# Output-projection residual accumulation in the attention phase: PSUM evacuation and add into x_res moved from the Scalar and GpSimd engines to the Vector engine

A Trainium2 kernel in raw Bass, reviewed for correctness before it was run.

## The reference

~~~python
import numpy as np
import jax
import jax.numpy as jnp
def _softmax(x, axis=-1):
    return jax.nn.softmax(x, axis=axis)
def _gelu(x):
    return jax.nn.gelu(x, approximate=True)
def _silu(x):
    return jax.nn.silu(x)
def _sigmoid(x):
    return jax.nn.sigmoid(x)
def _layernorm(x, axis=-1, eps=1e-05):
    m = jnp.mean(x, axis=axis, keepdims=True)
    v = jnp.var(x, axis=axis, keepdims=True)
    return (x - m) / jnp.sqrt(v + eps)
def _scatter_add(tgt, idx, src, axis=0):
    return tgt.at[idx].add(src)
def _segment_sum(src, seg, n):
    return jax.ops.segment_sum(src, seg, n)
kernel_name = 'mk_decoder_preln_d1_seqx_r4_ada215'
def setup_inputs(seed: int=0):
    np.random.seed(seed)
    _w = jnp.asarray
    def _rec_inputs():
        import jax
        import jax.numpy as jnp
        _rk = jax.random.key(seed)
        x = -0.000125 + 0.9999 * jax.random.normal(jax.random.fold_in(_rk, 1), (4, 512, 512), jnp.float32)
        _lenS = 512 - jax.random.randint(jax.random.fold_in(_rk, 7), (4,), 0, max(1, 512 // 4) + 1, jnp.int32)
        _lenS2 = 64 - jax.random.randint(jax.random.fold_in(_rk, 8), (4,), 0, max(1, 64 // 4) + 1, jnp.int32)
        _ctx_2048P = jax.random.normal(jax.random.fold_in(_rk, 11), (4, 16, 512), jnp.float32)
        _ctx_2048c = jax.random.dirichlet(jax.random.fold_in(_rk, 511), 0.3 * jnp.ones((16,), jnp.float32), (4, 64))
        _ctx_2048t = jnp.einsum('bsk,bkd->bsd', _ctx_2048c, _ctx_2048P)
        _ctx_2048t = _ctx_2048t * jax.lax.rsqrt(jnp.mean(jnp.square(_ctx_2048t)) + 1e-12) * 0.953939
        ctx_2048 = -0.000514642 + 1.00011 * (_ctx_2048t + 0.3 * jax.random.normal(jax.random.fold_in(_rk, 611), (4, 64, 512), jnp.float32))
        _validS = jnp.arange(512)[None, :] < _lenS[:, None]
        _validS2 = jnp.arange(64)[None, :] < _lenS2[:, None]
        _causal = jnp.tril(jnp.ones((512, 512), dtype=bool))
        mask_BxS2_bk0 = jnp.logical_not(jnp.broadcast_to(_validS2[:, :], (4, 64)))
        return (x, ctx_2048, mask_BxS2_bk0)
    x, ctx_2048, mask_BxS2_bk0 = _rec_inputs()
    def _L0_attn_setup():
        import jax, jax.numpy as jnp
        import numpy as np
        HQ, HKV, HD = (32, 8, 64)
        G = HQ // HKV
        SCALE = HD ** (-0.5)
        def _rope(x, offset=0):
            B, L, H, hd = x.shape
            inv = 1.0 / 10000.0 ** (jnp.arange(0, hd, 2, dtype=jnp.float32) / hd)
            pos = jnp.arange(offset, offset + L, dtype=jnp.float32)
            f = pos[:, None] * inv[None, :]
            c = jnp.cos(f)[None, :, None, :]
            s = jnp.sin(f)[None, :, None, :]
            x1, x2 = (x[..., 0::2], x[..., 1::2])
            out = jnp.stack([x1 * c - x2 * s, x1 * s + x2 * c], axis=-1)
            return out.reshape(x.shape)
        key = jax.random.key(seed)
        ks = jax.random.split(key, 5)
        B, L, D = (2, 512, 512)
        w = 0.02
        return {'x': jax.random.normal(ks[0], (B, L, D), dtype=jnp.float32), 'Wq': jax.random.normal(ks[1], (HQ * HD, D), dtype=jnp.float32) * w, 'Wk': jax.random.normal(ks[2], (HKV * HD, D), dtype=jnp.float32) * w, 'Wv': jax.random.normal(ks[3], (HKV * HD, D), dtype=jnp.float32) * w, 'Wo': jax.random.normal(ks[4], (D, HQ * HD), dtype=jnp.float32) * w}
    _L0_attn_all = _L0_attn_setup()
    _L0_attn_in = {k: v for k, v in _L0_attn_all.items() if k in ('Wq', 'Wk', 'Wv', 'Wo')}
    del _L0_attn_all
    def _L0_xattn_setup():
        import jax, jax.numpy as jnp
        import numpy as np
        key = jax.random.key(seed)
        k1, k2, k3 = jax.random.split(key, 3)
        B, S, D, M = (8, 512, 512, 128)
        hidden_states = jax.random.normal(k1, (B, S, D), dtype=jnp.float32)
        memory_tokens = jax.random.normal(k2, (B, M, D), dtype=jnp.float32)
        memory_mask = jax.random.randint(k3, (B, M), 0, 2).astype(jnp.bool_)
        return {'hidden_states': hidden_states, 'memory_tokens': memory_tokens, 'memory_mask': memory_mask}
    _L0_xattn_all = _L0_xattn_setup()
    _L0_xattn_in = {k: v for k, v in _L0_xattn_all.items() if k in ()}
    del _L0_xattn_all
    def _L0_ffn_setup():
        import jax, jax.numpy as jnp
        import numpy as np
        ALPHA = 1.702
        LIMIT = 7.0
        TOP_K = 2
        E, H, I = (8, 512, 512)
        B, S = (2, 512)
        key = jax.random.key(seed)
        ks = jax.random.split(key, 7)
        return {'hidden_states': jax.random.normal(ks[0], (B, S, H), dtype=jnp.float32), 'router_weight': jax.random.normal(ks[1], (E, H), dtype=jnp.float32) * 0.02, 'router_bias': jax.random.normal(ks[2], (E,), dtype=jnp.float32) * 0.02, 'gate_up_proj': jax.random.normal(ks[3], (E, H, 2 * I), dtype=jnp.float32) * 0.02, 'gate_up_proj_bias': jax.random.normal(ks[4], (E, 2 * I), dtype=jnp.float32) * 0.02, 'down_proj': jax.random.normal(ks[5], (E, I, H), dtype=jnp.float32) * 0.02, 'down_proj_bias': jax.random.normal(ks[6], (E, H), dtype=jnp.float32) * 0.02}
    _L0_ffn_all = _L0_ffn_setup()
    _L0_ffn_in = {k: v for k, v in _L0_ffn_all.items() if k in ('router_weight', 'router_bias', 'gate_up_proj', 'gate_up_proj_bias', 'down_proj', 'down_proj_bias')}
    del _L0_ffn_all
    return {'x': x, 'ctx_2048': ctx_2048, 'mask_BxS2_bk0': mask_BxS2_bk0, 'L0_attn_Wq': _L0_attn_in['Wq'], 'L0_attn_Wk': _L0_attn_in['Wk'], 'L0_attn_Wv': _L0_attn_in['Wv'], 'L0_attn_Wo': _L0_attn_in['Wo'], 'L0_ffn_router_weight': _L0_ffn_in['router_weight'], 'L0_ffn_router_bias': _L0_ffn_in['router_bias'], 'L0_ffn_gate_up_proj': _L0_ffn_in['gate_up_proj'], 'L0_ffn_gate_up_proj_bias': _L0_ffn_in['gate_up_proj_bias'], 'L0_ffn_down_proj': _L0_ffn_in['down_proj'], 'L0_ffn_down_proj_bias': _L0_ffn_in['down_proj_bias']}
def reference(x, ctx_2048, mask_BxS2_bk0, L0_attn_Wq, L0_attn_Wk, L0_attn_Wv, L0_attn_Wo, L0_ffn_router_weight, L0_ffn_router_bias, L0_ffn_gate_up_proj, L0_ffn_gate_up_proj_bias, L0_ffn_down_proj, L0_ffn_down_proj_bias):
    import jax
    import jax.numpy as jnp
    def _L0_attn_ref(x, Wq, Wk, Wv, Wo):
        import jax, jax.numpy as jnp
        import numpy as np
        HQ, HKV, HD = (32, 8, 64)
        G = HQ // HKV
        SCALE = HD ** (-0.5)
        def _rope(x, offset=0):
            B, L, H, hd = x.shape
            inv = 1.0 / 10000.0 ** (jnp.arange(0, hd, 2, dtype=jnp.float32) / hd)
            pos = jnp.arange(offset, offset + L, dtype=jnp.float32)
            f = pos[:, None] * inv[None, :]
            c = jnp.cos(f)[None, :, None, :]
            s = jnp.sin(f)[None, :, None, :]
            x1, x2 = (x[..., 0::2], x[..., 1::2])
            out = jnp.stack([x1 * c - x2 * s, x1 * s + x2 * c], axis=-1)
            return out.reshape(x.shape)
        B, L, D = x.shape
        q = (x @ Wq.T).reshape(B, L, HQ, HD)
        k = (x @ Wk.T).reshape(B, L, HKV, HD)
        v = (x @ Wv.T).reshape(B, L, HKV, HD)
        q = _rope(q)
        k = _rope(k)
        qh = q.transpose(0, 2, 1, 3).reshape(B, HKV, G, L, HD)
        kh = k.transpose(0, 2, 1, 3)
        vh = v.transpose(0, 2, 1, 3)
        attn = jnp.einsum('bkgqd,bkld->bkgql', qh, kh) * SCALE
        causal = jnp.arange(L)[:, None] >= jnp.arange(L)[None, :]
        attn = jnp.where(causal[None, None, None], attn, -jnp.inf)
        p = jax.nn.softmax(attn, axis=-1)
        out = jnp.einsum('bkgql,bkld->bkgqd', p, vh)
        out = out.reshape(B, HQ, L, HD).transpose(0, 2, 1, 3).reshape(B, L, HQ * HD)
        return out @ Wo.T
    def _L0_xattn_ref(hidden_states, memory_tokens, memory_mask):
        import jax, jax.numpy as jnp
        import numpy as np
        B, S, D = hidden_states.shape
        scale = 1.0 / jnp.sqrt(jnp.asarray(D, hidden_states.dtype))
        scores = jnp.einsum('bsd,bmd->bsm', hidden_states, memory_tokens) * scale
        neg_inf = jnp.asarray(-1e+30, scores.dtype)
        scores = jnp.where(memory_mask[:, None, :], scores, neg_inf)
        attn = jax.nn.softmax(scores, axis=-1)
        readout = jnp.einsum('bsm,bmd->bsd', attn, memory_tokens)
        valid_b = jnp.any(memory_mask, axis=-1)
        out = jnp.where(valid_b[:, None, None], readout, jnp.zeros_like(readout))
        return out
    def _L0_ffn_ref(hidden_states, router_weight, router_bias, gate_up_proj, gate_up_proj_bias, down_proj, down_proj_bias):
        import jax, jax.numpy as jnp
        import numpy as np
        ALPHA = 1.702
        LIMIT = 7.0
        TOP_K = 2
        E, H, I = (8, 512, 512)
        B, S = (2, 512)
        bsz, seq_len, hidden = hidden_states.shape
        h = hidden_states.reshape(-1, hidden)
        T = h.shape[0]
        logits = h @ router_weight.T + router_bias
        top_vals, top_idx = jax.lax.top_k(logits, TOP_K)
        top_w = jax.nn.softmax(top_vals, axis=-1)
        scores = jnp.zeros_like(logits).at[jnp.arange(T)[:, None], top_idx].set(top_w)
        gate_up = jnp.einsum('th,ehj->etj', h, gate_up_proj) + gate_up_proj_bias[:, None, :]
        gate = gate_up[..., ::2]
        up = gate_up[..., 1::2]
        gate = jnp.minimum(gate, LIMIT)
        up = jnp.clip(up, -LIMIT, LIMIT)
        glu = gate * jax.nn.sigmoid(gate * ALPHA)
        act = (up + 1.0) * glu
        expert_out = jnp.einsum('eti,eih->eth', act, down_proj) + down_proj_bias[:, None, :]
        out = jnp.einsum('te,eth->th', scores, expert_out)
        return out.reshape(bsz, seq_len, hidden)
    x = x + _L0_attn_ref(_layernorm(x, axis=-1), L0_attn_Wq, L0_attn_Wk, L0_attn_Wv, L0_attn_Wo)
    x = x + _L0_xattn_ref(_layernorm(x, axis=-1), ctx_2048, mask_BxS2_bk0)
    x = x + _L0_ffn_ref(_layernorm(x, axis=-1), L0_ffn_router_weight, L0_ffn_router_bias, L0_ffn_gate_up_proj, L0_ffn_gate_up_proj_bias, L0_ffn_down_proj, L0_ffn_down_proj_bias)
    return x
_drawn_inputs = setup_inputs
def setup_inputs(seed=0):
    import zlib
    import numpy as np
    out = dict(_drawn_inputs(seed))
    spreads = {}
    factors = {'L0_attn_Wq': 5.91,
     'L0_attn_Wk': 5.687,
     'L0_ffn_router_bias': 4.413,
     'L0_ffn_gate_up_proj_bias': 8.0,
     'L0_ffn_down_proj_bias': 4.883}
    for name, (base, spread) in spreads.items():
        noise = np.random.default_rng([zlib.crc32(name.encode()), seed]).standard_normal(out[name].shape)
        drawn = base * np.exp(spread * noise) if base else spread * noise
        out[name] = jnp.asarray(drawn.astype(out[name].dtype))
    for name, factor in factors.items():
        out[name] = (out[name] * factor).astype(out[name].dtype)
    return out
~~~

## The kernel before

This version passed the check below.

Parts that the change does not touch are left out, as marked.

~~~python
from contextlib import ExitStack
import numpy as np
import concourse.bass as bass
from concourse import mybir
F32 = mybir.dt.float32
F32R = mybir.dt.float32r
U32 = mybir.dt.uint32
U8 = mybir.dt.uint8
I32 = mybir.dt.int32
BF16 = mybir.dt.bfloat16
ALU = mybir.AluOpType
ACT = mybir.ActivationFunctionType
AX = mybir.AxisListType
P = 128
B, L, D = 4, 512, 512
T = B * L
TT = T // P
DC = D // P
HQ, HKV, HD = 32, 8, 64
G = HQ // HKV
QB = L // P
MEM = 64
E, I = 8, 512
IB = I // P
EPS = 1e-5
NEG = -3.0e38
MASKED = -1e30
M_SCALE = float(np.float32(1.0) / np.sqrt(np.float32(D)))
ALPHA, LIMIT = 1.702, 7.0
GROUPS = HKV
HEADS = B * G
PASSES = ((0, 0), (0, 1), (1, 0))
TILE = 256
NT = 2 * T // TILE + E - 1
REGIONS = E * T // TILE + NT
ROW = D + E
H_BUFS = 4
P_AT = [0, P, 3 * P, 6 * P]
P_LEN = 10 * P
PT_ZERO = 4 * P
PT_AT = [0, 5 * P, 9 * P, 8 * P]
PT_LEN = 12 * P
UNITS = [[(0, 0), (0, 1), (0, 2), (0, 3)], [(1, 1), (1, 2), (1, 3), (3, 3)], [(2, 2), (2, 3)]]
UNIT_PT = [0, PT_AT[1], PT_AT[2]]
# ... lines 45 to 49 left out
def ln_stats(nc, dve, s, norms):
    for pre, t, src, stats, mv, var_eps in norms:
        nc.vector.bn_stats(stats[:, t % 2, :], src).then_inc(s[pre + "stat_done"], 1)
    for pre, t, src, stats, mv, var_eps in norms:
        dve.wait_ge(s[pre + "stat_done"], t + 1)
        wait(dve, s[pre + "norm_done"], t - 1)
        nc.vector.bn_aggr(mv[:, t % 2, :], stats[:, t % 2, :]).then_inc(s[pre + "aggr_done"], 1)
    for pre, t, src, stats, mv, var_eps in norms:
        k = t % 2
        dve.wait_ge(s[pre + "aggr_done"], t + 1)
        nc.vector.tensor_scalar(var_eps[:, k, 0:1], mv[:, k, 1:2], EPS, None, ALU.add).then_inc(s[pre + "eps_done"], 1)
        nc.vector.tensor_scalar(var_eps[:, k, 1:2], mv[:, k, 0:1], -1.0, None, ALU.mult).then_inc(s[pre + "eps_done"], 1)
def ln_norm(nc, pool, s, pre, t, src, dst, var_eps, half, rstd):
    k = t % 2
    pool.wait_ge(s[pre + "eps_done"], 2 * t + 2)
    nc.gpsimd.tensor_tensor(rstd[:, k:k + 1], var_eps[:, k, 0:1], half[:, :], ALU.pow).then_inc(s[pre + "rstd_done"], 1)
    pool.wait_ge(s[pre + "rstd_done"], t + 1)
    nc.gpsimd.tensor_scalar(dst, src, var_eps[:, k, 1:2], rstd[:, k:k + 1], ALU.add, ALU.mult).then_inc(s[pre + "norm_done"], 1)
def decoder_layer(nc, x, ctx, ctx_cols, mem_mask, wqkv, wo_rows, router_cols, router_b, gu_w, gu_b, down_w, down_b,
                  cos_t, sin_t, causal_t, ident_t, iota_t, out):
    stack = ExitStack()
    with stack:
        def sb(name, shape, dt=F32):
            return stack.enter_context(nc.sbuf_tensor(name, shape, dt))
        def sem(name):
            return stack.enter_context(nc.semaphore(name))
# ... lines 76 to 82 left out
        bank = [stack.enter_context(nc.psum_tensor(f"bank{i}", [P, 512], F32)) for i in range(8)]
# ... lines 84 to 86 left out
        def sa(name, shape, dt=F32):
            return attn.enter_context(nc.sbuf_tensor(name, shape, dt))
        xn = [sa("xn_hi", [P, DC, T], F32R), sa("xn_lo", [P, DC, T], F32R)]
        w1_raw = sa("w1_raw", [P, DC, 3 * P])
        w2_raw = sa("w2_raw", [P, 2, D])
        w1 = [sa("w1_hi", [P, DC, 3 * P], F32R), sa("w1_lo", [P, DC, 3 * P], F32R)]
        w2 = [sa("w2_hi", [P, 2, D], F32R), sa("w2_lo", [P, 2, D], F32R)]
        cos = sa("cos", [P, L])
        sin = sa("sin", [P, L])
        causal = sa("causal", [P, L])
        probs = sa("probs", [P, 3, P_LEN])
        pt = [[sa(f"pt{b}_hi", [P, PT_LEN], F32R), sa(f"pt{b}_lo", [P, PT_LEN], F32R)] for b in range(2)]
        q_st = sa("q_st", [P, G, L], F32R)
        k_hi = sa("k_hi", [P, 2, L], F32R)
        k_lo = sa("k_lo", [P, 2, L], F32R)
        v_st = sa("v_st", [P, 2, QB, P], F32R)
        rot = sa("rot", [P, L])
        rope = sa("rope", [P, 2, L])
        wo_out = sa("wo_out", [P, 2, D])
        v_and_o = sa("v_and_o", [P, L])
        o_part, v_t = v_and_o[0:HD, :], v_and_o[HD:P, :]
        o_f = sa("o_f", [P, L])
        o_st = [sa("o_hi", [P, 4, L], F32R), sa("o_lo", [P, 4, L], F32R)]
        neg_max = sa("neg_max", [P, 3, QB])
        row_sum = sa("row_sum", [P, 3, QB])
        row_inv = sa("row_inv", [P, 3, QB])
        ln_out = probs
        S_BANK, T_BANK, O_BANK, PJ_BANK, WO_BANK = bank[0:3], bank[3:5], bank[5], bank[6], bank[7]
        s = {name: sem(name) for name in (
            "const_in", "ident_in", "x_first", "x_in0", "x_in1", "x_in2", "x_in3", "zero_done", "half_done",
            "stat_done", "aggr_done", "eps_done", "rstd_done", "norm_done", "lnt_done", "ln_hi", "ln_lo",
            "w1_in", "w2_in", "w1_hi_done", "w1_lo_done", "w2_hi_done",
            "w2_lo_done", "proj_done", "vt_done", "rope_in", "rot_sin", "rope_sum", "rope_hi", "k_lo_done", "q_lo_done",
            "v_tr", "v_hi_done", "v_lo_done", "scores_done", "masked_done", "exp_done",
            "recip_done", "pnorm_done", "ptrans_done", "pt_hi_done", "pt_lo_done", "pv_done", "opart_done",
            "oadd_done", "o_hi_done", "o_lo_done", "wo_done", "wo_out_done", "woacc_done")}
        def settled(eng):
            eng.nop(nofuse=True)
        def pe_ln(pe, t):
            pe.wait_ge(s["norm_done"], t + 1)
            wait(pe, s["ln_lo"], t - 3)
            for c in range(DC):
                last = nc.tensor.transpose(bank[t % 4][:, c * P:(c + 1) * P], ln_out[:, t % 2, c * P:(c + 1) * P], ident[:, :])
            last.then_inc(s["lnt_done"], 1)
        def pe_proj(pe, b, r):
            first = True
            for c in range(DC):
                for sp, mp in PASSES:
                    last = nc.tensor.matmul(PJ_BANK[:, :], w1[sp][:, c, r * P:(r + 1) * P], xn[mp][:, c, b * L:(b + 1) * L],
                                            start=first, stop=(c == DC - 1 and (sp, mp) == PASSES[-1]))
                    first = False
            last.then_inc(s["proj_done"], 1)
        def pe_vt(pe, m):
            pe.wait_ge(s["vt_done"], m + 1)
            settled(pe)
            for j in range(QB):
                last = nc.tensor.transpose(PJ_BANK[:, j * HD:(j + 1) * HD], v_t[:, j * P:(j + 1) * P], ident[HD:P, HD:P])
            last.then_inc(s["v_tr"], 1)
        def pe_scores(pe, n, m, h, kb):
# ... lines 146 to 164 left out
        def pe_pv(pe, n, m, hb, vb):
            pe.wait_ge(s["pt_lo_done"], 3 * n + 3)
            pe.wait_ge(s["v_lo_done"], m + 1)
            wait(pe, s["oadd_done"], n)
            for j in range(QB):
                for a in range(2):
# ... lines 171 to 178 left out
        def pe_wo(pe, m, mb, t, dst=None):
            pe.wait_ge(s["o_lo_done"], 2 * m + 2)
            if dst is None:
                dst = WO_BANK
                wait(pe, s["wo_out_done"], 4 * m + t)
            first = True
            for k in range(2):
                for sp, mp in PASSES:
                    last = nc.tensor.matmul(dst[:, :], o_st[sp][:, 2 * mb + k, t * P:(t + 1) * P], w2[mp][:, k, :],
                                            start=first, stop=(k == 1 and (sp, mp) == PASSES[-1]))
                    first = False
            last.then_inc(s["wo_done"], 1)
        def pe_group(pe, g, r):
            for c in range(HEADS + (isinstance(g, int) and g == GROUPS - 1)):
# ... lines 193 to 235 left out
                if dh == 0 and d_before_last:
                    pe_wo(pe, dm - 2, db % 2, 3)
        def act_split(dst, src, sem_):
            nc.scalar.activation(dst, src, ACT.Copy).then_inc(sem_, 1)
        def act_exp(act, n, hb):
            for i in (3, 2, 1, 0):
# ... lines 242 to 267 left out
        def act_w2(act, g):
            act.wait_ge(s["w2_in"], 16 * g + 16)
            wait(act, s["wo_done"], 16 * g)
            for k in range(2):
                act_split(w2[0][:, k, :], w2_raw[:, k, :], s["w2_hi_done"])
        def act_pt(act, n, hb, u):
            act.wait_ge(s["ptrans_done"], 3 * n + u + 1)
            if u == 0:
                wait(act, s["pv_done"], n - 1)
            w = P * len(UNITS[u])
            act_split(pt[hb][0][:, UNIT_PT[u]:UNIT_PT[u] + w], T_BANK[u % 2][:, 0:w], s["pt_hi_done"])
        def act_opart(act, n):
            act.wait_ge(s["pv_done"], n + 1)
            wait(act, s["oadd_done"], n)
            act_split(o_part, O_BANK[HD:P, :], s["opart_done"])
        def act_o(act, n, m, k):
            act.wait_ge(s["oadd_done"], n + 1)
            wait(act, s["wo_done"], 4 * m - 4)
            act_split(o_st[0][:, k, :], o_f[:, :], s["o_hi_done"])
        def act_wo(act, m, t, src=WO_BANK):
            act.wait_ge(s["wo_done"], 4 * m + t + 1)
            wait(act, s["woacc_done"], 4 * m + t - 1)
            nc.scalar.activation(wo_out[:, t % 2, :], src[:, :], ACT.Copy).then_inc(s["wo_out_done"], 1)
        def act_group(act, g, r):
            for c in range(HEADS + (isinstance(g, int) and g == GROUPS - 1)):
                b, h = divmod(c, G)
                n, m = HEADS * g + c, B * g + b
                front = c < HEADS
                begun = not (isinstance(g, int) and g == 0 and c == 0)
                more = not (isinstance(g, int) and g == GROUPS - 1 and c >= HEADS - 1)
                next_batch = not (isinstance(g, int) and g == GROUPS - 1 and b >= B - 1)
                d = c - 1
                db, dh = divmod(d, G)
                dn_, dm = HEADS * g + d, B * g + db
                d_here = not (isinstance(g, int) and g == 0 and d < 0)
                d_begun = not (isinstance(g, int) and g == 0 and d < 1)
                d_last = not (isinstance(g, int) and g == 0 and db < 1)
                d_before_last = not (isinstance(g, int) and g == 0 and db < 2)
                if d_begun:
                    act_pt(act, dn_ - 1, (d + 1) % 2, 2)
                if h == 0 and begun and front:
                    act_rope(act, m, 2, b % 2)
                if h in (1, 2) and next_batch:
                    act_rope(act, m + 1, h - 1, (b + 1) % 2)
                if more:
                    act_exp(act, n + 1, (r + c + 1) % 3)
                if h == 0 and next_batch:
                    act_vt(act, m + 1, 3 * m + 4)
                if d_here:
                    act_pt(act, dn_, d % 2, 0)
                    act_pt(act, dn_, d % 2, 1)
                if dh == 3 and d_last:
                    act_wo(act, dm - 1, 2)
                if h == 3 and next_batch:
                    act_v(act, m + 1, (b + 1) % 2)
                if d_begun:
                    act_opart(act, dn_ - 1)
                if dh in (1, 2) and d_last:
                    act_wo(act, dm - 1, dh - 1)
                if dh == 0 and d_before_last:
                    act_wo(act, dm - 2, 3)
                if d_begun and dh % 2 == 0:
                    act_o(act, dn_ - 1, dm if dh else dm - 1, (d // 2 - 1) % 4)
                if dh == 0 and db == 1:
                    act_w2(act, g)
                if (b, h) in W1_SLOTS and not (isinstance(g, int) and g == GROUPS - 1):
                    act_w1(act, g + 1, W1_SLOTS[b, h])
        def dve_lo(dst, src, hi, sem_):
            nc.vector.tensor_tensor(dst, src, hi.bitcast(F32), ALU.subtract).then_inc(sem_, 1)
        def dve_masked(dve, n, hb):
            wait(dve, s["ptrans_done"], 3 * n - 6)
            for i in (3, 2, 1, 0):
                k = (2, 2, 1, 0)[i]
# ... lines 341 to 344 left out
                nc.vector.tensor_tensor_reduce(
                    out=probs[:, hb, P_AT[i]:P_AT[i] + (i + 1) * P], in0=S_BANK[k][:, at:at + (i + 1) * P],
                    in1=causal[:, (QB - 1 - i) * P:L], scale=-HD ** -0.5, scalar=-NEG, op0=ALU.add, op1=ALU.min,
                    accum_out=neg_max[:, hb, i:i + 1]).then_inc(s["masked_done"], 1)
        def dve_recip(dve, n, hb):
            dve.wait_ge(s["exp_done"], 4 * n + 4)
            nc.vector.reciprocal(row_inv[:, hb, :], row_sum[:, hb, :]).then_inc(s["recip_done"], 1)
        def dve_rope_in(dve, m, r, mb):
# ... lines 353 to 359 left out
            nc.vector.tensor_tensor(rope[0:rows, (mb + r) % 2, :], PJ_BANK[0:rows, :], cos[0:rows, :], ALU.mult)
            nc.vector.stream_shuffle(rot[0:rows, :], PJ_BANK[0:rows, :], [p ^ 1 for p in range(32)]).then_inc(s["rope_in"], 1)
        def dve_q_lo(dve, m, r, mb):
            dve.wait_ge(s["rope_hi"], 6 * m + 2 * r + 2)
# ... lines 364 to 377 left out
        def dve_pt(dve, n, hb, u):
            dve.wait_ge(s["pt_hi_done"], 3 * n + u + 1)
            w = P * len(UNITS[u])
            dve_lo(pt[hb][1][:, UNIT_PT[u]:UNIT_PT[u] + w], T_BANK[u % 2][:, 0:w], pt[hb][0][:, UNIT_PT[u]:UNIT_PT[u] + w], s["pt_lo_done"])
        def dve_oadd(dve, n, odd, pairs_before):
            dve.wait_ge(s["opart_done"], n + 1)
            wait(dve, s["o_lo_done"], pairs_before)
            r = HD if odd else 0
            nc.vector.tensor_tensor(o_f[r:r + HD, :], O_BANK[0:HD, :], o_part, ALU.add).then_inc(s["oadd_done"], 1)
        def dve_o(dve, pair, k):
            dve.wait_ge(s["o_hi_done"], pair + 1)
            dve_lo(o_st[1][:, k, :], o_f[:, :], o_st[0][:, k, :], s["o_lo_done"])
        def dve_group(dve, g, r):
            for c in range(HEADS + (isinstance(g, int) and g == GROUPS - 1)):
                b, h = divmod(c, G)
                n, m = HEADS * g + c, B * g + b
                front = c < HEADS
                begun = not (isinstance(g, int) and g == 0 and c == 0)
                more = not (isinstance(g, int) and g == GROUPS - 1 and c >= HEADS - 1)
                next_batch = not (isinstance(g, int) and g == GROUPS - 1 and b >= B - 1)
                d = c - 1
                db, dh = divmod(d, G)
                dn_, dm = HEADS * g + d, B * g + db
                d_here = not (isinstance(g, int) and g == 0 and d < 0)
                d_begun = not (isinstance(g, int) and g == 0 and d < 1)
                d_last = not (isinstance(g, int) and g == 0 and db < 1)
                d_before_last = not (isinstance(g, int) and g == 0 and db < 2)
                if more:
                    dve_masked(dve, n + 1, (r + c + 1) % 3)
                if d_begun:
                    dve_pt(dve, dn_ - 1, (d + 1) % 2, 2)
                if d_begun and dh % 2 == 1 and not (isinstance(g, int) and g == 0 and d == 1):
                    dve_o(dve, HEADS // 2 * g + (d - 1) // 2 - 1, ((d - 1) // 2 - 1) % 4)
                if h == 0 and begun and front:
                    dve_q_lo(dve, m, 2, b % 2)
                if h == 2 and next_batch:
                    dve_q_lo(dve, m + 1, 1, (b + 1) % 2)
                if dh == 1 and db == 1:
                    dve_w2(dve, g)
                if h < 3 and next_batch:
                    dve_rope_in(dve, m + 1, h, (b + 1) % 2)
                if more:
                    dve_recip(dve, n + 1, (r + c + 1) % 3)
                if d_here:
                    dve_pt(dve, dn_, d % 2, 0)
                    dve_pt(dve, dn_, d % 2, 1)
                if h == 3 and next_batch:
                    dve_v(dve, m + 1, (b + 1) % 2)
                if d_begun:
                    dve_oadd(dve, dn_ - 1, (d - 1) % 2, HEADS // 2 * g + (d - 1) // 2)
        def pool_rope(pool, m, r, mb):
            pool.wait_ge(s["rope_in"], 3 * m + r + 1)
            rows = HD if r == 0 else P
            nc.gpsimd.tensor_tensor(rot[0:rows, :], rot[0:rows, :], sin[0:rows, :], ALU.mult).then_inc(s["rot_sin"], 1)
            pool.wait_ge(s["rot_sin"], 3 * m + r + 1)
            nc.gpsimd.tensor_tensor(rope[0:rows, (mb + r) % 2, :], rope[0:rows, (mb + r) % 2, :], rot[0:rows, :], ALU.add).then_inc(s["rope_sum"], 1)
        def pool_norm(pool, n, hb):
            pool.wait_ge(s["recip_done"], n + 1)
            settled(pool)
            for i in (3, 2, 1, 0):
                row = probs[:, hb, P_AT[i]:P_AT[i] + (i + 1) * P]
                nc.gpsimd.tensor_scalar(row, row, row_inv[:, hb, i:i + 1], 0.0, ALU.mult, ALU.add).then_inc(s["pnorm_done"], 1)
        def pool_k_lo(pool, m, mb):
            pool.wait_ge(s["rope_hi"], 6 * m + 2)
            wait(pool, s["pnorm_done"], 16 * m - 8)
            wait(pool, s["woacc_done"], 4 * m - 9)
            for half_ in range(2):
                nc.gpsimd.tensor_tensor(k_lo[half_ * HD:(half_ + 1) * HD, mb, :], rope[0:HD, mb, :], k_hi[0:HD, mb, :].bitcast(F32),
                                        ALU.subtract).then_inc(s["k_lo_done"], 1)
            pool.wait_ge(s["k_lo_done"], 2 * m + 2)
        def pool_woacc(pool, m, b, t):
            pool.wait_ge(s["wo_out_done"], 4 * m + t + 1)
            tile = x_res[:, b * QB + t, :]
            nc.gpsimd.tensor_tensor(tile, wo_out[:, t % 2, :], tile, ALU.add).then_inc(s["woacc_done"], 1)
        def pool_group(pool, g, r):
            for c in range(HEADS + (isinstance(g, int) and g == GROUPS - 1)):
                b, h = divmod(c, G)
                n, m = HEADS * g + c, B * g + b
                front = c < HEADS
                begun = not (isinstance(g, int) and g == 0 and c == 0)
                more = not (isinstance(g, int) and g == GROUPS - 1 and c >= HEADS - 1)
                next_batch = not (isinstance(g, int) and g == GROUPS - 1 and b >= B - 1)
                d = c - 1
                db, dh = divmod(d, G)
                dn_, dm = HEADS * g + d, B * g + db
                d_here = not (isinstance(g, int) and g == 0 and d < 0)
                d_begun = not (isinstance(g, int) and g == 0 and d < 1)
                d_last = not (isinstance(g, int) and g == 0 and db < 1)
                d_before_last = not (isinstance(g, int) and g == 0 and db < 2)
                if h == 1 and next_batch:
                    pool_k_lo(pool, m + 1, (b + 1) % 2)
                if h < 3 and next_batch:
                    pool_rope(pool, m + 1, h, (b + 1) % 2)
                if more:
                    pool_norm(pool, n + 1, (r + c + 1) % 3)
                if dh and d_last:
                    pool_woacc(pool, dm - 1, (db - 1) % B, dh - 1)
                if dh == 0 and d_before_last:
                    pool_woacc(pool, dm - 2, (db - 2) % B, 3)
                if (b, h) in W1_SLOTS and not (isinstance(g, int) and g == GROUPS - 1):
                    w1_lo(nc.gpsimd, pool, g + 1, W1_SLOTS[b, h])
        def sp_w1(sp, g):
            wait(sp, s["w1_lo_done"], 3 * g)
            if not isinstance(g, int):
                settled(sp)
            sp.dma_start(w1_raw[:, :, :], wqkv[bass.ds(g * P, P), :, :]).then_inc(s["w1_in"], 16)
        def sp_w2(sp, g):
            wait(sp, s["w2_lo_done"], 2 * g)
            if not isinstance(g, int):
                settled(sp)
            sp.dma_start(w2_raw[:, :, :], wo_rows[bass.ds(g * P, P), :, :]).then_inc(s["w2_in"], 16)
        with nc.Block() as block:
            @block.sync
            def _(sp):
                sp.dma_start(x_res[:, 0:1, :], xr[:, 0:1, :]).then_inc(s["x_first"], 16)
                sp.dma_start(x_res[:, 1:QB, :], xr[:, 1:QB, :]).then_inc(s["x_in0"], 16)
                sp_w1(sp, 0)
                for b in range(1, B):
                    sp.dma_start(x_res[:, b * QB:(b + 1) * QB, :], xr[:, b * QB:(b + 1) * QB, :]).then_inc(s[f"x_in{b}"], 16)
                    if b == 1:
                        sp.dma_start(cos[:, :], cos_t).then_inc(s["const_in"], 16)
# ... lines 499 to 537 left out
            def _(act):
# ... lines 539 to 552 left out
                        act_rope(act, 0, 1, 0)
                act_v(act, 0, 0)
                act_rope(act, 0, 2, 0)
                act_exp(act, 0, 0)
                act_group(act, 0, 0)
                with act.Fori(0, (GROUPS - 2) // 3) as q:
                    for i in range(1, 4):
                        act_group(act, 3 * q + i, i % 3)
                act_group(act, GROUPS - 1, (GROUPS - 1) % 3)
                act_pt(act, HEADS * GROUPS - 1, 1, 2)
                act_opart(act, HEADS * GROUPS - 1)
                act_o(act, HEADS * GROUPS - 1, B * GROUPS - 1, 3)
                act_wo(act, B * GROUPS - 2, 3)
                for t in range(QB):
                    act_wo(act, B * GROUPS - 1, t, (*S_BANK, PJ_BANK)[t])
            @block.vector
            def _(dve):
                for hb in range(2):
                    for a in range(2):
                        nc.vector.memset(pt[hb][a][:, PT_ZERO:PT_ZERO + P].bitcast(F32), 0.0).then_inc(s["zero_done"], 1)
                def ln_lo(t):
                    dve.wait_ge(s["ln_hi"], t + 1)
                    dve_lo(xn[1][:, :, t * P:(t + 1) * P], bank[t % 4][:, :].rearrange("p (c n) -> p c n", c=DC),
                           xn[0][:, :, t * P:(t + 1) * P], s["ln_lo"])
                for t in range(TT + 3):
                    if t < TT:
                        dve.wait_ge(s[f"x_in{t // QB}" if t else "x_first"], 16)
                        ln_stats(nc, dve, s, [("", t, x_res[:, t, :], stats, mv, var_eps)])
                    if t >= 3:
                        ln_lo(t - 3)
# ... lines 583 to 594 left out
                dve_v(dve, 0, 0)
                dve_q_lo(dve, 0, 2, 0)
                dve_masked(dve, 0, 0)
                dve_recip(dve, 0, 0)
                dve_group(dve, 0, 0)
                with dve.Fori(0, (GROUPS - 2) // 3) as q:
                    for i in range(1, 4):
                        dve_group(dve, 3 * q + i, i % 3)
                dve_group(dve, GROUPS - 1, (GROUPS - 1) % 3)
                dve_pt(dve, HEADS * GROUPS - 1, 1, 2)
                dve_oadd(dve, HEADS * GROUPS - 1, 1, HEADS * GROUPS // 2 - 1)
                dve_o(dve, HEADS * GROUPS // 2 - 1, 3)
            @block.gpsimd
            def _(pool):
                nc.gpsimd.memset(half[:, :], -0.5).then_inc(s["half_done"], 1)
                pool.wait_ge(s["half_done"], 1)
                for t in range(TT):
                    wait(pool, s["lnt_done"], t - 1)
                    ln_norm(nc, pool, s, "", t, x_res[:, t, :], ln_out[:, t % 2, 0:D], var_eps, half, rstd)
                    if t == 10:
                        pool.wait_ge(s["const_in"], 48)
                        pool_rope(pool, 0, 0, 0)
                    if t == 12:
                        pool.wait_ge(s["norm_done"], 13)
                        pool_k_lo(pool, 0, 0)
                    if t == 14:
                        pool_rope(pool, 0, 1, 0)
                pool_rope(pool, 0, 2, 0)
                pool_norm(pool, 0, 0)
                pool_group(pool, 0, 0)
                with pool.Fori(0, (GROUPS - 2) // 3) as q:
                    for i in range(1, 4):
                        pool_group(pool, 3 * q + i, i % 3)
                pool_group(pool, GROUPS - 1, (GROUPS - 1) % 3)
                pool_woacc(pool, B * GROUPS - 2, B - 2, 3)
                for t in range(QB):
                    pool_woacc(pool, B * GROUPS - 1, B - 1, t)
        attn.close()
        def st(name, shape, dt=F32):
            return stack.enter_context(nc.sbuf_tensor(name, shape, dt))
        h_rows = nc.dram_tensor("h_rows", (T, ROW), F32, kind="Internal").ap()
        acc = nc.dram_tensor("acc", (T + TILE, D), F32, kind="Internal").ap()
        accr = acc[0:T, :].rearrange("(t p) d -> p t d", p=P)
        h_rowsr = h_rows.rearrange("(t p) d -> p t d", p=P)
        ctx_raw = st("ctx_raw", [P, B, D])
        ctx_hi = st("ctx_hi", [P, B, D], F32R)
        ctx_lo = st("ctx_lo", [P, B, D], F32R)
        ctx_t = st("ctx_t", [P, B, DC, MEM])
        mask_u8 = st("mask_u8", [P, B * MEM], U8)
# ... lines 644 to 744 left out
        CONSTS = 15
        z = {name: sem("z_" + name) for name in names2}
        M_TR, M_SC, A_TR, A_OUT, H_TR, H_LOG, RANK, SLOTS = bank
        IDX_AT = P
# ... lines 749 to 820 left out
        def dve_idx(dve):
# ... lines 822 to 826 left out
            nc.vector.scalar_tensor_tensor(out=idx[:, :], in0=SLOTS[:, IDX_AT:IDX_AT + 2 * NT], scalar=-1.0, in1=empty[:, :],
                                           op0=ALU.add, op1=ALU.add).then_inc(z["idx_done"], 1)
        def act_ctx(act, b):
            act.wait_ge(z["mem_in"], 32)
            act_split(ctx_hi[:, b, :], ctx_raw[:, b, :], z["ctx_hi_done"])
        def pool_ctx(pool, b):
            pool.wait_ge(z["ctx_hi_done"], b + 1)
            nc.gpsimd.tensor_tensor(ctx_lo[:, b, :], ctx_raw[:, b, :], ctx_hi[:, b, :].bitcast(F32), ALU.subtract).then_inc(z["ctx_lo_done"], 1)
        def act_mt(act, t):
            act.wait_ge(z["mt_tr"], t + 1)
            wait(act, z["msc_done"], t)
            nc.scalar.activation(xt[:, :, :], M_TR[:, :].rearrange("p (c n) -> p c n", c=DC), ACT.Copy).then_inc(z["mt_done"], 1)
        def act_m_exp(act, t):
            act.wait_ge(z["m3"], t + 1)
# ... lines 841 to 854 left out
        def dve_logits(dve, t):
            dve.wait_ge(z["log_done"], t + 1)
            nc.vector.tensor_tensor(logits[:, 0, :], H_LOG[:, 0:E], rb[:, :], ALU.add).then_inc(z["l1"], 1)
        def dve_m_scores(dve, t):
            b, k = t // QB, t % 2
            dve.wait_ge(z["msc_done"], t + 1)
            wait(dve, z["at_tr"], t - 1)
            nc.vector.tensor_tensor_reduce(out=m_sc[:, k, :], in0=M_SC[:, 0:MEM], in1=mask_add[:, b, :], scale=M_SCALE, scalar=NEG,
                                           op0=ALU.add, op1=ALU.max, accum_out=m_neg[:, k, 0:1]).then_inc(z["m1"], 1)
        def dve_logits_sum(dve, t):
            dve.wait_ge(z["l1"], t + 1)
            nc.vector.tensor_tensor(logits[:, 1, :], H_LOG[:, E:2 * E], logits[:, 0, :], ALU.add).then_inc(z["l2"], 1)
        def dve_m_neg(dve, t):
            k = t % 2
# ... lines 869 to 890 left out
        def dve_q_hot(dve, q):
# ... lines 892 to 898 left out
            dve.wait_ge(z["gexp_done"], q + 1)
            nc.vector.tensor_scalar(g_den[:, t0:t1], g_exp[:, t0:t1, 1], 1.0, None, ALU.add).then_inc(z["gate_step"], 1)
            dve.wait_ge(z["gate_step"], 5 * q + 1)
            nc.vector.tensor_tensor(chosen[:, t0:t1, :], one_hot[:, t0:t1, 0, :], one_hot[:, t0:t1, 1, :], ALU.add).then_inc(z["sel_done"], 1)
            dve.wait_ge(z["gate_step"], 5 * q + 2)
            nc.vector.reciprocal(g_w[:, t0:t1, 0], g_den[:, t0:t1]).then_inc(z["gate_step"], 1)
        def dve_q_share(dve, q):
# ... lines 906 to 912 left out
            dve.wait_ge(z["gate_step"], 5 * q + 5)
            nc.vector.tensor_tensor(share[:, t0:t1, :], pick[:, t0:t1, 0, :], pick[:, t0:t1, 1, :], ALU.add).then_inc(z["share_done"], 1)
        def dve_q_place(dve, q):
            t0, t1 = q * QB, q * QB + QB
            dve.wait_ge(z["rank_mm"], q + 1)
            nc.vector.tensor_tensor(place[:, :, :], RANK[:, 0:QB * E].rearrange("p (t e) -> p t e", t=QB),
                                    e_start[:, 0:E].unsqueeze(1).to_broadcast([P, QB, E]), ALU.add).then_inc(z["place_done"], 1)
            dve.wait_ge(z["place_done"], 3 * q + 1)
            for j in range(2):
# ... lines 922 to 946 left out
        def dve_table(dve):
# ... lines 948 to 964 left out
            nc.vector.scalar_tensor_tensor(out=shift[:, :], in0=tiles_from[:, :], scalar=-float(TILE // P), in1=e_rows[:, :],
                                           op0=ALU.mult, op1=ALU.add).then_inc(z["table"], 1)
            step[0] += 1
            then(nc.vector.reduce_sum(tile_e[:, :], passed[:, :, :], AX.X))
# ... lines 969 to 985 left out
        def dve_x_mem(dve, t):
            dve.wait_ge(z["read_done"], t + 1)
            dve.wait_ge(z["m_inv_done"], t + 1)
            nc.vector.scalar_tensor_tensor(out=x_res[:, t, :], in0=A_OUT[:, :], scalar=m_inv[:, t % 2, 1:2], in1=x_res[:, t, :],
                                           op0=ALU.mult, op1=ALU.add).then_inc(z["x_mem"], 1)
        M_AT, EXP_AT, READ_AT, ADD_AT, H_AT, TOP_AT = range(1, 7)
        ROUNDS = TT + TOP_AT + 3
# ... lines 993 to 1024 left out
        def pool_y(pool, tau):
# ... lines 1026 to 1030 left out
            for h in range(2):
                nc.gpsimd.indirect_dma_start(out=acc, out_offset=bass.IndirectOffsetOnAxis(ap=idx[:, 2 * tau + h:2 * tau + h + 1], axis=0),
                                             in_=y[:, 2 * k + h, :], in_offset=None, compute_op=ALU.add).then_inc(z["y_add"], 16)
        def act_gu_hi(act, u):
            tau, ib = divmod(u, IB)
# ... lines 1036 to 1051 left out
        def dve_bias(dve, tau):
            k = tau % 2
            dve.wait_ge(z[f"b_in{k}"], 16 * (tau // 2 + 1))
            nc.vector.tensor_tensor(bias[:, k, :, :], bias_raw[:, k, :, :], bias_add[:, :, :], ALU.add).then_inc(z["bias_done"], 1)
        def dve_shares(dve, tau):
            k = tau % 2
# ... lines 1058 to 1063 left out
        GU_BANK, Y_BANK, XT = bank[0:3], bank[3:6], bank[6:8]
# ... lines 1065 to 1121 left out
        def dve_gu(dve, u):
# ... lines 1123 to 1126 left out
            dve.wait_ge(z["gu_mm"], 2 * u + 2)
            nc.vector.tensor_scalar(gate[:, w, :], GU_BANK[u % 3][:, 0:TILE], bias[:, k, ib, 0:1], LIMIT, ALU.add, ALU.min).then_inc(z["gate_done"], 1)
            wait(dve, z["al_done"], u - 1)
            nc.vector.tensor_scalar(up[:, w, :], GU_BANK[u % 3][:, TILE:2 * TILE], bias[:, k, ib, 1:2], LIMIT + 1.0, ALU.add, ALU.min).then_inc(z["up_done"], 1)
        def dve_act(dve, u):
            w = u % 2
# ... lines 1133 to 1151 left out
        def act_y(act, tau):
# ... lines 1153 to 1155 left out
            for h in range(2):
                if h == 0:
                    act.wait_ge(z["y_first"], tau + 1)
                else:
                    act.wait_ge(z["dn_mm"], IB * (tau + 1))
                nc.scalar.activation(y[:, 2 * k + h, :], Y_BANK[(2 * tau + h) % 3][:, :], ACT.Copy, scale=sh[:, tau % 3, h:h + 1]).then_inc(z["ys_done"], 1)
        NU = NT * IB
        with nc.Block() as block:
            @block.sync
            def _(sp):
# ... lines 1166 to 1179 left out
                for t in range(TT):
                    sp.wait_ge(z["h_norm_done"], t + 1)
                    sp.dma_start(h_rowsr[:, t, 0:D], ln_h[:, t % H_BUFS, :]).then_inc(z[f"h_in{t % H_BUFS}"], 16)
                    if t % QB == QB - 1:
                        b = t // QB
                        sp.dma_start(accr[:, b * QB:(b + 1) * QB, :], x_res[:, b * QB:(b + 1) * QB, :]).then_inc(z["acc_in"], 16)
                        if b >= 2:
                            share_rows(b - 2)
# ... lines 1188 to 1266 left out
            def _(dve):
                for k in range(ROUNDS):
# ... lines 1269 to 1283 left out
                    if k == M_AT:
                        dve.wait_ge(z["small_in"], 48)
                        nc.vector.tensor_copy(mask_f[:, :, :], mask_u8[:, :].rearrange("p (b m) -> p b m", b=B)).then_inc(z["mask_tab"], 1)
                        dve.wait_ge(z["mask_tab"], 1)
                        nc.vector.tensor_scalar(mask_add[:, :, :], mask_f[:, :, :], -1.0, -MASKED / M_SCALE, ALU.add, ALU.mult).then_inc(z["mask_tab"], 1)
                        nc.vector.reduce_max(valid[:, :], mask_f[:, :, :], AX.X).then_inc(z["mask_tab"], 1)
                        dve.wait_ge(z["mask_tab"], 3)
# ... lines 1291 to 1334 left out
            def _(pool):
                nc.gpsimd.memset(down_raw[:, :], 0.0).then_inc(z["const_done"], 1)
                for view, steps, base, by_row in ((tok_id[:, :], [[P, TT]], 1, 1), (e_start[:, :], [[T, E + 1]], 0, 0), (e_rows[:, :], [[T // P, E + 1]], 0, 0),
                                                   (e_iota[:, :], [[1, E + 1]], 0, 0), (t_iota[:, :], [[1, NT]], 0, 0), (k_tile[:, :], [[TILE, E]], 0, 0),
# ... lines 1339 to 1342 left out
                pool.wait_ge(z["const_done"], 11)
                nc.gpsimd.tensor_scalar(expert_row[32:2 * 32, :], expert_row[32:2 * 32, :], -32.0, None, ALU.add).then_inc(z["const_done"], 1)
                pool.wait_ge(z["const_done"], 12)
                nc.gpsimd.memset(ones[:, :], 1.0).then_inc(z["const_done"], 1)
                pool.wait_ge(z["const_done"], 13)
                nc.gpsimd.affine_select(before_me[:, :], ones[:, :], [[1, P]], ALU.is_gt, 0.0, base=0, channel_multiplier=-1).then_inc(z["const_done"], 1)
                nc.gpsimd.memset(xg[:, :, :, :], 0.0).then_inc(z["const_done"], 1)
                for k in range(ROUNDS):
                    if k < TT:
# ... lines 1352 to 1396 left out
def kernel(**inputs):
# ... lines 1398 to 1405 left out
    for name, a in arrays.items():
        args.append(nc.dram_tensor(name, a.shape, mybir.dt.from_np(a.dtype), kind="ExternalInput").ap())
    out = nc.dram_tensor("out", (B, L, D), F32, kind="ExternalOutput").ap()
# ... lines 1409 to 1412 left out
~~~

## The change

The attention output projection used to leave PSUM by a ScalarE copy into `wo_out`, after which GpSimd added it to `x_res`. The new `dve_woacc` does both in one VectorE `tensor_tensor`, which reads the PSUM bank and adds it in place to the residual tile. This drops the staging buffer, the `woacc_done` semaphore and one cross-engine hop. `wo_out_done` now marks both the bank as free and the residual as updated.

~~~diff
--- before.py
+++ after.py
@@ -101,9 +101,8 @@
         k_lo = sa("k_lo", [P, 2, L], F32R)
         v_st = sa("v_st", [P, 2, QB, P], F32R)
         rot = sa("rot", [P, L])
         rope = sa("rope", [P, 2, L])
-        wo_out = sa("wo_out", [P, 2, D])
         v_and_o = sa("v_and_o", [P, L])
         o_part, v_t = v_and_o[0:HD, :], v_and_o[HD:P, :]
         o_f = sa("o_f", [P, L])
         o_st = [sa("o_hi", [P, 4, L], F32R), sa("o_lo", [P, 4, L], F32R)]
@@ -118,9 +117,9 @@
             "w1_in", "w2_in", "w1_hi_done", "w1_lo_done", "w2_hi_done",
             "w2_lo_done", "proj_done", "vt_done", "rope_in", "rot_sin", "rope_sum", "rope_hi", "k_lo_done", "q_lo_done",
             "v_tr", "v_hi_done", "v_lo_done", "scores_done", "masked_done", "exp_done",
             "recip_done", "pnorm_done", "ptrans_done", "pt_hi_done", "pt_lo_done", "pv_done", "opart_done",
-            "oadd_done", "o_hi_done", "o_lo_done", "wo_done", "wo_out_done", "woacc_done")}
+            "oadd_done", "o_hi_done", "o_lo_done", "wo_done", "wo_out_done")}
         def settled(eng):
             eng.nop(nofuse=True)
         def pe_ln(pe, t):
             pe.wait_ge(s["norm_done"], t + 1)
@@ -283,12 +282,8 @@
         def act_o(act, n, m, k):
             act.wait_ge(s["oadd_done"], n + 1)
             wait(act, s["wo_done"], 4 * m - 4)
             act_split(o_st[0][:, k, :], o_f[:, :], s["o_hi_done"])
-        def act_wo(act, m, t, src=WO_BANK):
-            act.wait_ge(s["wo_done"], 4 * m + t + 1)
-            wait(act, s["woacc_done"], 4 * m + t - 1)
-            nc.scalar.activation(wo_out[:, t % 2, :], src[:, :], ACT.Copy).then_inc(s["wo_out_done"], 1)
         def act_group(act, g, r):
             for c in range(HEADS + (isinstance(g, int) and g == GROUPS - 1)):
                 b, h = divmod(c, G)
                 n, m = HEADS * g + c, B * g + b
@@ -315,18 +310,12 @@
                     act_vt(act, m + 1, 3 * m + 4)
                 if d_here:
                     act_pt(act, dn_, d % 2, 0)
                     act_pt(act, dn_, d % 2, 1)
-                if dh == 3 and d_last:
-                    act_wo(act, dm - 1, 2)
                 if h == 3 and next_batch:
                     act_v(act, m + 1, (b + 1) % 2)
                 if d_begun:
                     act_opart(act, dn_ - 1)
-                if dh in (1, 2) and d_last:
-                    act_wo(act, dm - 1, dh - 1)
-                if dh == 0 and d_before_last:
-                    act_wo(act, dm - 2, 3)
                 if d_begun and dh % 2 == 0:
                     act_o(act, dn_ - 1, dm if dh else dm - 1, (d // 2 - 1) % 4)
                 if dh == 0 and db == 1:
                     act_w2(act, g)
@@ -386,8 +375,12 @@
             nc.vector.tensor_tensor(o_f[r:r + HD, :], O_BANK[0:HD, :], o_part, ALU.add).then_inc(s["oadd_done"], 1)
         def dve_o(dve, pair, k):
             dve.wait_ge(s["o_hi_done"], pair + 1)
             dve_lo(o_st[1][:, k, :], o_f[:, :], o_st[0][:, k, :], s["o_lo_done"])
+        def dve_woacc(dve, m, b, t, src=WO_BANK):
+            dve.wait_ge(s["wo_done"], 4 * m + t + 1)
+            tile = x_res[:, b * QB + t, :]
+            nc.vector.tensor_tensor(tile, src[:, :], tile, ALU.add).then_inc(s["wo_out_done"], 1)
         def dve_group(dve, g, r):
             for c in range(HEADS + (isinstance(g, int) and g == GROUPS - 1)):
                 b, h = divmod(c, G)
                 n, m = HEADS * g + c, B * g + b
@@ -420,12 +413,18 @@
                     dve_recip(dve, n + 1, (r + c + 1) % 3)
                 if d_here:
                     dve_pt(dve, dn_, d % 2, 0)
                     dve_pt(dve, dn_, d % 2, 1)
+                if dh == 3 and d_last:
+                    dve_woacc(dve, dm - 1, (db - 1) % B, 2)
                 if h == 3 and next_batch:
                     dve_v(dve, m + 1, (b + 1) % 2)
                 if d_begun:
                     dve_oadd(dve, dn_ - 1, (d - 1) % 2, HEADS // 2 * g + (d - 1) // 2)
+                if dh in (1, 2) and d_last:
+                    dve_woacc(dve, dm - 1, (db - 1) % B, dh - 1)
+                if dh == 0 and d_before_last:
+                    dve_woacc(dve, dm - 2, (db - 2) % B, 3)
         def pool_rope(pool, m, r, mb):
             pool.wait_ge(s["rope_in"], 3 * m + r + 1)
             rows = HD if r == 0 else P
             nc.gpsimd.tensor_tensor(rot[0:rows, :], rot[0:rows, :], sin[0:rows, :], ALU.mult).then_inc(s["rot_sin"], 1)
@@ -439,17 +438,12 @@
                 nc.gpsimd.tensor_scalar(row, row, row_inv[:, hb, i:i + 1], 0.0, ALU.mult, ALU.add).then_inc(s["pnorm_done"], 1)
         def pool_k_lo(pool, m, mb):
             pool.wait_ge(s["rope_hi"], 6 * m + 2)
             wait(pool, s["pnorm_done"], 16 * m - 8)
-            wait(pool, s["woacc_done"], 4 * m - 9)
             for half_ in range(2):
                 nc.gpsimd.tensor_tensor(k_lo[half_ * HD:(half_ + 1) * HD, mb, :], rope[0:HD, mb, :], k_hi[0:HD, mb, :].bitcast(F32),
                                         ALU.subtract).then_inc(s["k_lo_done"], 1)
             pool.wait_ge(s["k_lo_done"], 2 * m + 2)
-        def pool_woacc(pool, m, b, t):
-            pool.wait_ge(s["wo_out_done"], 4 * m + t + 1)
-            tile = x_res[:, b * QB + t, :]
-            nc.gpsimd.tensor_tensor(tile, wo_out[:, t % 2, :], tile, ALU.add).then_inc(s["woacc_done"], 1)
         def pool_group(pool, g, r):
             for c in range(HEADS + (isinstance(g, int) and g == GROUPS - 1)):
                 b, h = divmod(c, G)
                 n, m = HEADS * g + c, B * g + b
@@ -469,12 +463,8 @@
                 if h < 3 and next_batch:
                     pool_rope(pool, m + 1, h, (b + 1) % 2)
                 if more:
                     pool_norm(pool, n + 1, (r + c + 1) % 3)
-                if dh and d_last:
-                    pool_woacc(pool, dm - 1, (db - 1) % B, dh - 1)
-                if dh == 0 and d_before_last:
-                    pool_woacc(pool, dm - 2, (db - 2) % B, 3)
                 if (b, h) in W1_SLOTS and not (isinstance(g, int) and g == GROUPS - 1):
                     w1_lo(nc.gpsimd, pool, g + 1, W1_SLOTS[b, h])
         def sp_w1(sp, g):
             wait(sp, s["w1_lo_done"], 3 * g)
@@ -561,11 +551,8 @@
                 act_group(act, GROUPS - 1, (GROUPS - 1) % 3)
                 act_pt(act, HEADS * GROUPS - 1, 1, 2)
                 act_opart(act, HEADS * GROUPS - 1)
                 act_o(act, HEADS * GROUPS - 1, B * GROUPS - 1, 3)
-                act_wo(act, B * GROUPS - 2, 3)
-                for t in range(QB):
-                    act_wo(act, B * GROUPS - 1, t, (*S_BANK, PJ_BANK)[t])
             @block.vector
             def _(dve):
                 for hb in range(2):
                     for a in range(2):
@@ -603,8 +590,11 @@
                 dve_group(dve, GROUPS - 1, (GROUPS - 1) % 3)
                 dve_pt(dve, HEADS * GROUPS - 1, 1, 2)
                 dve_oadd(dve, HEADS * GROUPS - 1, 1, HEADS * GROUPS // 2 - 1)
                 dve_o(dve, HEADS * GROUPS // 2 - 1, 3)
+                dve_woacc(dve, B * GROUPS - 2, B - 2, 3)
+                for t in range(QB):
+                    dve_woacc(dve, B * GROUPS - 1, B - 1, t, (*S_BANK, PJ_BANK)[t])
             @block.gpsimd
             def _(pool):
                 nc.gpsimd.memset(half[:, :], -0.5).then_inc(s["half_done"], 1)
                 pool.wait_ge(s["half_done"], 1)
@@ -625,11 +615,8 @@
                 with pool.Fori(0, (GROUPS - 2) // 3) as q:
                     for i in range(1, 4):
                         pool_group(pool, 3 * q + i, i % 3)
                 pool_group(pool, GROUPS - 1, (GROUPS - 1) % 3)
-                pool_woacc(pool, B * GROUPS - 2, B - 2, 3)
-                for t in range(QB):
-                    pool_woacc(pool, B * GROUPS - 1, B - 1, t)
         attn.close()
         def st(name, shape, dt=F32):
             return stack.enter_context(nc.sbuf_tensor(name, shape, dt))
         h_rows = nc.dram_tensor("h_rows", (T, ROW), F32, kind="Internal").ap()
~~~

## The check

The check is the build for the chip, then a run in the instruction-level simulator with its race detector on. The run must end, and the outputs must be finite and agree with the reference within bounds. The ways it can end:

A. it passes
B. a data race: two accesses to the same memory (SBUF, PSUM or DRAM) that nothing orders, a PSUM bank conflict among them
C. a semaphore race: a wait that different increments can meet, or an increment or clear that is not ordered with a wait and can change what the wait sees
D. deadlock or hang: instructions wait on each other for ever, whether the build finds the cycle, the simulator stops, or the run times out
E. NaN or inf turns up in an output or on the way
F. wrong values: finite, but they differ from the reference by more than the check allows
G. a read of memory that was never written or still holds another tile's data, or an access out of bounds
H. the build refuses the kernel: no space, an operand or instruction that the hardware rules do not allow, or a check of the builder such as low-precision accumulation
I. the chip stops the program with an error

## The review, before the run

**WO_BANK reuse.** PE writes the bank and VectorE is now its only reader. `dve.wait_ge(s["wo_done"], 4 * m + t + 1)` orders the read after the matmul group. `wait(pe, s["wo_out_done"], 4 * m + t)` in `pe_wo` holds the next group until the add completes. The add carries the increment itself, so the bank is not rewritten under the read. No other engine touches bank 7 in this phase.

**Counts.** In group 0, d=5, 6, 7 (db=1) give (m=0, t=0, 1, 2), and d=8 (db=2, dh=0) gives (0, 3). At c=0 of a later group, d=-1 gives db=-1, dh=3. That is m=4g-2 with b=(-2)%4=2, the right batch. At db=0 and dh=1, m=4g-1 and b=3. The last group's extra trip c=16 gives (30, 2). The tail adds (30, 3) and (31, 0..3), so there are 128 adds in the order PE issues them. `wo_out_done` has one incrementing engine, as does `wo_done`.

**x_res across groups.** The add for (m+4, t) reads what (m, t) wrote. The same engine is not enough, but there is a chain: the earlier add increments `wo_out_done`, PE waits on it, PE increments `wo_done`, and VectorE waits on that. The tail groups with an explicit `dst` skip PE's `wo_out_done` wait. The m=30 groups already waited for at least 120, which covers m=27.

**x_res against the first layernorm.** GpSimd reads the tile in `ln_norm`. `norm_done` gates `pe_ln`, and PE order then leads to `wo_done` and the VectorE write. VectorE itself waited on the x loads before its statistics.

**Deadlock.** VectorE now blocks on PE, so what follows each wait matters.
- At dh=3 the add stands before `dve_oadd(dn_-1)`. PE's `pe_wo(dm-1, …, 2)` cannot need that oadd. The old `act_wo` stood before `act_opart(dn_-1)`, which feeds the oadd, and that version ran.
- At dh=1, 2 and 0 the add is the last VectorE work of the trip. PE would have to need the next trip's `dve_masked(n+2)` to hang. Scores up to n+2 need only `masked(n+1)`, which is issued at the start of this trip.
- `o_lo_done >= 2m+2` for t=0 is met by `dve_o` early in the dh=1 trip, ahead of the add.

**Removed waits.** `pool_k_lo` lost `woacc_done >= 4m-9`. That waited for GpSimd's own latest residual add, and GpSimd no longer issues those adds. Protection of `k_lo` against PE comes from `pnorm_done >= 16m-8`, meaning heads up to 4m-3. Each was normalised only after its scores were read. The previous users of the buffer are heads 4m-8 to 4m-5, so this suffices.

ScalarE loses knowledge it gained from `act_wo`. `act_o` keeps `wo_done >= 4m-4`, and `act_w2` keeps `wo_done >= 16g`. `dve_w2` follows ScalarE through `w2_hi_done`.

**Tail banks.** `(*S_BANK, PJ_BANK)[t]` are read by VectorE instead of ScalarE, each after its own `wo_done` count. Later reuse of the banks and of `x_res` lies beyond the end of the block. The previous version also left its last adds without an explicit wait there.

**Operands and numerics.** There is one PSUM input, one SBUF input and an fp32 SBUF output, all [128, 512] from partition 0. The Trainium skill's PSUM page allows VectorE at most one PSUM tensor input, and this respects it. There are no two SBUF inputs in different quadrants. The arithmetic is the same fp32 sum without the copy. `x_res` indices are static Python integers, and only wait values depend on the loop variable. Freeing `wo_out` only reduces SBUF use.

**Least trusted place.** The middle of `pe_group` is not shown. The position of `pe_wo` relative to PE's other waits is inferred from the ScalarE ordering. A leftover `woacc_done` in hidden code would stop the build, but every visible use is gone.

Chances: A 88%, B 4%, C 1%, D 4%, E 0.5%, F 1%, G 0.5%, H 1%, I 0%.

Forecast: A

## The result

The version passed the check. It also gave the right result on a Trainium2 chip.

## Why

The pass decides the outcome. The lines below explain it, and the orderings named are read from the code.

**PSUM bank 7.** PE writes `WO_BANK` and VectorE reads it. The add waits with `dve.wait_ge(s["wo_done"], 4 * m + t + 1)`, and its own instruction raises `wo_out_done`. PE waits with `wait(pe, s["wo_out_done"], 4 * m + t)` before the next group, so every earlier add has finished before PE writes again. A PE wait one lower would let a matmul write the bank under the read (not run).

**Counts.** PE raises `wo_done` once per (m, t), and VectorE raises `wo_out_done` once per (m, t). Group 0 adds (0, 0), (0, 1), (0, 2) at d=5, 6, 7 and (0, 3) at d=8. A later group opens with d=-1, so db=-1 and dh=3, and it adds (4g-2, 2) into batch `(db - 1) % B` = 2. With the last group's extra trip and the five tail adds, the total is 32 * 4 = 128. The tile index comes from the static `db`. The runtime group number enters only the wait values.

**The residual tile.** Groups m and m+4 add into the same tile. The order does not rest on VectorE's program order alone. The earlier add raises `wo_out_done`, PE waits for it and later raises `wo_done`, and VectorE waits for that. The tail passes an explicit `dst` and skips PE's wait. The m=30 groups had already waited for at least 120, while m=27 ends at 112.

**Deadlock.** Each new add must not stand ahead of VectorE work that PE needs before the matching `pe_wo`.

- At dh=3 the add precedes `dve_oadd`. Before the change, `act_wo` preceded `act_opart`, and `dve_oadd` waits for `opart_done`. The oadd was therefore already behind that `pe_wo`, and VectorE's later work gained no new ordering there.
- At dh=1, 2 and 0 the add ends the VectorE trip. The next trip starts with `dve_masked` for head n+2, then `dve_pt` of unit 2. That `dve_pt` waits for `pt_hi_done` from an `act_pt` which formerly came after `act_wo`, so it and all VectorE work after it were already behind the `pe_wo`.
- In VectorE's queue this leaves `dve_masked(n + 2)` behind the `pe_wo` to check. It would close a cycle if PE, ahead of that `pe_wo`, issued scores that need the bank emptied by `dve_masked(n + 2)`. The run ended, so PE does not.
- PE gains edges too. `wo_out_done` now comes from VectorE, so the next `pe_wo` into `WO_BANK` stands behind all the VectorE work ahead of the add, such as `dve_rope_in` and `dve_oadd`. The PE order that would settle this by reading is not shown; the run ended, so these edges close no cycle.
- `o_lo_done >= 2 * m + 2` is met by the `dve_o` early in the dh=1 trip, ahead of the t=0 add. Placing the add before that `dve_o` would make VectorE wait on PE while PE waits on VectorE (not run).

**Removed waits.** `pool_k_lo` lost `wait(pool, s["woacc_done"], 4 * m - 9)`, a wait on GpSimd's own latest residual add, which no longer exists there. `k_lo` is still guarded by `wait(pool, s["pnorm_done"], 16 * m - 8)`. That covers heads through 4m-3, and the last readers of the same buffer are heads 4m-8 to 4m-5. ScalarE keeps `wait(act, s["wo_done"], 4 * m - 4)` in `act_o` and the 16g wait in `act_w2`.

**Values.** The add is the same fp32 sum without the staging copy, in place at equal indices, with one PSUM input.

**Not settled.** The evidence gives neither how long any wait holds its engine nor the effect on speed. The hand-over of `x_res` to the next block is not visible as a wait. The previous version left GpSimd's last adds the same way and also passed.

## On a chip

A simulator pass leaves open whether real overlap would bring a PSUM collision, which the Trainium skill's PSUM page says raises an error and can return wrong data, or a stale same-engine read, which its VectorE page reports for consecutive instructions with no semaphore between them. For `WO_BANK` and the `x_res` tiles both are closed by the `wo_done` and `wo_out_done` chain. For the tail banks the code shown orders VectorE's read after PE's write. The one chip result shown was right.

## The review in hindsight

The forecast of A was right. The deciding steps were the bank hand-over, "The add carries the increment itself, so the bank is not rewritten under the read", and the chain through PE that orders two adds into one `x_res` tile without leaning on VectorE's program order.

The deadlock step also picked the right spot: "PE would have to need the next trip's `dve_masked(n+2)` to hang." It did not say why the rest of the next trip could be ignored. The code shows the reason: the following `dve_pt` of unit 2 waits for `pt_hi_done`, which ScalarE formerly raised only after `act_wo`. All VectorE work from there on was already behind the same `pe_wo`, so in VectorE's queue only `dve_masked` was left to check. The review also did not work through the other direction, that PE's next `pe_wo` now waits behind the VectorE work ahead of the add.

The claim that scores need only `masked(n+1)` cannot be checked in the lines shown. The review named the hidden middle of `pe_group` as its least trusted place.

## What to carry to other kernels

When work moves from one engine to another, list the orderings that the new position adds to that engine's queue and those of every engine that now waits for its signal, and compare them with those the old version already had through its semaphores. A cycle that the old version did not have must contain at least one new ordering. Where the moved instruction updates memory in place, look for a semaphore chain from one update to the next, since the Trainium skill's VectorE page reports stale same-engine reads without one. For each wait deleted with the old code, find the remaining wait that still guards the buffer and work out its count.
